# A change to a kernel

A Trainium2 kernel in raw Bass. Each change is traced through the code before it is run; then its result is given, and at the end why.

## The inputs

From the reference program:

~~~python
kernel_name = 'mk_vit_tower_d1_tok_img768_r4_c86105'
~~~

The reference program's inputs, by name, type and shape:

~~~text
x: float32 [16, 3, 64, 64]
L0_tok_W0: float32 [64, 48]
L0_tok_b0: float32 [64]
L0_tok_W1: float32 [64, 192]
L0_tok_b1: float32 [64]
L0_tok_W2: float32 [64, 768]
L0_tok_b2: float32 [64]
L0_tok_Wf: float32 [192, 192]
L0_tok_bf: float32 [192]
L0_tok_idx0: int32 [4096]
L0_tok_idx1: int32 [1024]
L0_tok_idx2: int32 [256]
L0_attn_w_qkv: float32 [576, 192]
L0_attn_g_qkv: float32 [192]
L0_attn_w_proj: float32 [192, 192]
L0_attn_g_proj: float32 [192]
L0_ffn_moe0_W1: float32 [192, 768]
L0_ffn_moe0_b1: float32 [768]
L0_ffn_moe0_W2: float32 [768, 192]
L0_ffn_moe0_b2: float32 [192]
L0_ffn_A1_W: float32 [5, 192, 768]
L0_ffn_A1_b: float32 [5, 768]
L0_ffn_A2_W: float32 [5, 768, 192]
L0_ffn_A2_b: float32 [5, 192]
L0_ffn_G_W: float32 [6, 192, 2]
L0_ffn_mids: int32 [64]
~~~

## The kernel

This version passes the check below. Parts that the changes do not touch are left out, as marked.

~~~python
import concourse.bass as bass
from concourse import mybir
from contextlib import ExitStack
F32 = mybir.dt.float32
BF16 = mybir.dt.bfloat16
I32 = mybir.dt.int32
ALU = mybir.AluOpType
ACT = mybir.ActivationFunctionType
AX = mybir.AxisListType
B = 16
N = 256
C = 192
H, D = 12, 16
NC = N // 128
KC = C // 96
G = H // 4
U = H // 2
HID = 768
NF = HID // 128
NCLS, NEXP = 6, 5
GP = 16
T1, T2 = 64, 16
P0, P1, P2 = 3, 12, 48
ZR = T1 + T2
PARTS = 6
EPS = 1e-5
MAGIC = 1.5 * 2.0 ** 23
QMAX = 127.0
def vit_tower(nc, x0, x1, x2, idx0, idx1, idx2, w0, w1, w2, b012, wf, bf, wqkv, gqkv, wproj, gproj,
              mw1, mb1, mw2, mb2, aw1, ab1, aw2, ab2, gw, out):
    ctx = ExitStack()
    with ctx:
        def sb(name, shape, dt=F32):
            return ctx.enter_context(nc.sbuf_tensor(name, shape, dt))
        def sem(name):
            return ctx.enter_context(nc.semaphore(name))
        def sems(name, n):
            return [sem(f"{name}{i}") for i in range(n)]
# ... lines 39 to 57 left out
        wp = sb("wp", [96, KC, C], BF16)
# ... lines 59 to 90 left out
        i_p = sb("i_p", [128, NC, C], BF16)
        iT_p = sb("iT_p", [96, KC, N], BF16)
# ... lines 93 to 100 left out
        hb = [sb(f"hb{i}", [128, NC, C]) for i in range(2)]
        hid = sb("hid", [128, NF, N])
        o_sb = sb("o_sb", [128, NC, C])
# ... lines 104 to 136 left out
        PS = ctx.enter_context(nc.psum_tensor("PS", [128, 8, 512], F32))
# ... lines 138 to 156 left out
        W_STEPS, T_STEPS, Z_STEPS = 12, 20, 30
# ... lines 158 to 163 left out
        f1, gelud, f2, out_done, stored = sems("f1", NF), sems("gelud", NF), sem("f2"), sems("out_done", NC), sems("stored", NC)
# ... lines 165 to 173 left out
        p_pow, p_int, p_t, p_tc, p_ps = sem("p_pow"), sem("p_int"), sem("p_t"), sem("p_tc"), sem("p_ps")
        n_steps, xn_done = sems("n_step", 5), sem("xn_done")
        n_pow, n_t, n_tc, hb_done, cls_done = sem("n_pow"), sem("n_t"), sem("n_tc"), sem("hb_done"), sem("cls_done")
# ... lines 177 to 180 left out
            def __init__(self, eng, t, loop=None):
                self.t, self.eng, self.loop = t, eng, loop
                self.seen = {}
            def __call__(self, off):
                if self.loop is None:
                    return min(self.t + off, B)
                k = self.t + off
                if k not in self.seen:
                    self.seen[k] = self.eng.snap(self.loop + k)
                return self.seen[k]
        def wait(eng, s, count, by=1):
            if isinstance(count, int):
                if count > 0:
                    eng.wait_ge(s, by * count)
            else:
                eng.wait_ge(s, count * by if by != 1 else count)
        def wait_alone(eng, s, count, by=1):
            wait(eng, s, count, by)
            eng.sem_inc(s_carrier)
        LOOP, LAST = 4, B + 1
        def steps(eng, body):
            for t in range(-1, LOOP):
                body(At(eng, t), t, t % 2)
            with eng.Fori(LOOP, B - 2, 2) as i:
                seen = {}
                for p in range(2):
                    at = At(eng, p, i)
                    at.seen = seen
                    body(at, LOOP, p)
            for t in range(B - 2, LAST + 1):
                body(At(eng, t), t, t % 2)
        def has(t):
            return 0 <= t < B, t + 1 < B, 1 <= t <= B, t >= 2
        def third_part(eng, side):
            slot = (5, 2)[side]
            return eng.tensor_tensor(stack[:, side, :, :, D * slot:D * (slot + 1)],
                                     rest[:, side, :, :].rearrange("p c (h d) -> p c h d", d=D),
                                     part2[:, side, :, :].rearrange("p c (h d) -> p c h d", d=D), ALU.subtract)
        STACK_BANK = (5, 0, 1, 2, 3, 6)
        BY_ACT = (1, 4)
        QK_BANK = (5, 7)
        PV_BANK = (6, 6, 4)
        @block.sync
        def _(sp):
# ... lines 225 to 257 left out
            sp.dma_start(gw_sb[:, :, :], gw).then_inc(s_ew, 16)
            def body(at, t, par):
                attn, front, back, ffn = has(t)
                if attn:
                    wait_alone(sp, scoresT[U - 1], at(-1))
                    wait(sp, shift_c, at(1))
                    sp.dma_start(qk[par][96:98, 0, :, :], shiftT[:, :]).then_inc(shift_rows, 16)
                if ffn:
                    img = at(-2)
                    wait_alone(sp, out_done[0], at(-1))
                    sp.dma_start(out[bass.ds(img, 1), NCLS:128, :].rearrange("a p n -> p a n"), o_sb[NCLS:128, 0:1, :])\
                      .then_inc(stored[0], 16)
                    wait_alone(sp, out_done[1], at(-1))
                    sp.dma_start(out[bass.ds(img, 1), 128:N, :].rearrange("a p n -> p a n"), o_sb[:, 1:2, :])\
                      .then_inc(stored[1], 16)
            steps(sp, body)
            sp.wait_ge(n_steps[1], B)
# ... lines 275 to 277 left out
            sp.dma_start(out.rearrange("b i n -> i b n")[0:NCLS, :, :], ocls[:, :]).then_inc(e_out, 16)
            sp.wait_ge(stored[0], 16 * B)
            sp.wait_ge(stored[1], 16 * B)
            sp.wait_ge(e_out, 16)
        @block.gpsimd
        def _(pool):
# ... lines 284 to 305 left out
            pool.wait_ge(s_g0, 16 * NC * GP)
            def body(at, t, par):
                attn, front, back, ffn = has(t)
                if front:
# ... lines 310 to 325 left out
                if front:
                    wait(pool, q_steps[7], at(2))
                    wait_alone(pool, q_t, at(1))
                    pool.tensor_scalar(i_q[:, :, :], r_q[:, :, :], -MAGIC, 1.0, ALU.add, ALU.mult).then_inc(q_int, 1)
                if back:
                    wait(pool, p_steps[7], at(0))
                    wait_alone(pool, p_t, at(-1))
                    pool.tensor_scalar(i_p[:, :, :], r_p[:, :, :], -MAGIC, 1.0, ALU.add, ALU.mult).then_inc(p_int, 1)
                if front:
                    for c in range(NC):
# ... lines 336 to 347 left out
                if back:
                    wait(pool, out_done[1], at(-2))
                    hrow = h_all[:, bass.ds(at(-1), 1), :, :].rearrange("p a c n -> p (a c) n")
                    pool.tensor_tensor(hb[1 - par][:, :, :], hrow,
                                       mb2_sb[:, :].unsqueeze(1).broadcast_to([128, NC, C]), ALU.add).then_inc(hb_done, 1)
                    wait(pool, n_tc, at(0))
                    pool.tensor_copy(clsT[:, :, :, bass.ds(at(-1), 1)].rearrange("p k i a -> p k (i a)"),
                                     xnT[1 - par][:, :, 0:NCLS]).then_inc(cls_done, 1)
            steps(pool, body)
            pool.memset(own[:, :, :], 1.0).then_inc(s_zero, 1)
# ... lines 358 to 376 left out
        def _(act):
            def body(at, t, par):
                attn, front, back, ffn = has(t)
                def gelu(f):
                    if ffn:
                        wait(act, f1[f], at(-1))
                        if f == 0:
                            wait(act, f2, at(-2))
                        nc.scalar.activation(hid[:, f, :], PS[:, 4 + f % 2, 0:N], ACT.Gelu, bias=mb1_sb[:, f:f + 1])\
                            .then_inc(gelud[f], 1)
                def exp(u):
                    if attn:
                        wait(act, scoresT[u], at(1))
                        if u == 0:
                            wait(act, pv[G - 1], at(0))
                        if u >= 4:
                            wait(act, pv[0], at(1))
                        nc.scalar.activation(probs[:, u % 4, :, :, :].rearrange("p a c n -> p (a c n)"),
                                             PS[:, 2 * (u % 2):2 * (u % 2) + 2, :].rearrange("p a n -> p (a n)"),
                                             ACT.Exp, scale=float(D) ** -0.5).then_inc(expd[u], 1)
                def out_t(g):
                    if attn:
                        wait(act, pv[g], at(1))
                        if g == 0:
                            wait(act, o_t, at(0))
                        nc.scalar.copy(oT[:, g, :], PS[:, PV_BANK[g], 0:N]).then_inc(oT_done[g], 1)
                def load_table(func):
                    nc.scalar.activation(spare[0:1, :], mb1_sb[0:1, 0:1], func, scale=0.0)
                if ffn:
                    load_table(ACT.Gelu)
                for f in range(3):
# ... lines 408 to 418 left out
                gelu(5)
                if attn:
                    wait(act, shift_t, at(1))
                    wait(act, shift_rows, at(0), 16)
# ... lines 423 to 441 left out
                if front:
# ... lines 443 to 449 left out
                    for w in BY_ACT:
                        wait(act, stk_t[w], at(2))
                        nc.scalar.copy(qk[1 - par][0:96, :, 2 * w:2 * w + 2, :].rearrange("p s h n -> p s (h n)"),
                                       PSb[0:96, STACK_BANK[w], :].rearrange("p (s n) -> p s n", s=2)).then_inc(stk_c[w], 1)
                if back:
                    wait(act, n_t, at(0))
                    wait(act, f1[NF - 1], at(-2))
                    wait(act, cls_done, at(-2))
                    nc.scalar.copy(xnT[1 - par][:, :, :].rearrange("p k n -> p (k n)"), PS[0:96, 4, :]).then_inc(n_tc, 1)
            for k in range(11):
                act.wait_ge(s_fps, k + 1)
                nrow = GP * P0 if k == 0 else 96
                nc.scalar.copy(fused[0:nrow, k, :], PS[0:nrow, k % 8, 0:C]).then_inc(s_fsb, 1)
            for k in range(8):
                act.wait_ge(s_fps, W_STEPS + k + 1)
                dst = (x2T if k < 4 else x1T)[:, :, 4 * (k % 4):4 * (k % 4) + 4, :]
                src = PS[0:96, k, :].rearrange("p (b j n) -> p j b n", b=4, j=8 if k < 4 else 2)
                nc.scalar.copy(dst, src).then_inc(s_fsb, 1)
            act.wait_ge(s_fw, 48)
            steps(act, body)
            act.wait_ge(s_const, 4)
            for a in range(NEXP):
                act.wait_ge(e_b, a + 1)
                if a < 3:
                    view = hexp[:, 3:5, :, :].rearrange("p c f (l s b) -> p c s f l b", l=3, s=2)
                    for s in range(2):
                        last = nc.scalar.activation(view[:, s, s, :, a, :], hpre[:, a % 2, :, s, :], ACT.Gelu)
                else:
                    view = hexp[:, 0:3, :, :].rearrange("p c f (l s b) -> p c l s f b", l=3, s=2)
                    for l in range(3):
# ... lines 480 to 484 left out
        def _(dve):
            V = nc.vector
# ... lines 487 to 502 left out
            for k, (a, b) in enumerate(((0, 3 * C), (3 * C, 4 * C))):
                last = V.tensor_reduce(wabs[:, k:k + 1], w_raw[:, :, a:b], AX.XY, ALU.add, apply_absolute_value=True)
            last.then_inc(s_wsum, 1)
            dve.wait_ge(s_wsum, 2)
# ... lines 507 to 512 left out
            for k, (a, b) in enumerate(((0, 3 * C), (3 * C, 4 * C))):
                V.tensor_scalar(w_rnd[:, :, a:b], w_raw[:, :, a:b], wscale[0:96, 2 + k:3 + k], MAGIC, ALU.mult, ALU.add)\
                 .then_inc(s_wt, 1)
            dve.wait_ge(s_wt, 5)
            V.tensor_scalar(w_raw[:, :, :], w_rnd[:, :, :], -MAGIC, 1.0, ALU.add, ALU.min).then_inc(s_wt, 1)
            dve.wait_ge(s_wt, 6)
            V.tensor_scalar(wq[:, :, :], w_raw[:, :, 0:3 * C], -1.0, None, ALU.max).then_inc(s_wt, 1)
            V.tensor_scalar(wp[:, :, :], w_raw[:, :, 3 * C:4 * C], -1.0, None, ALU.max).then_inc(s_wt, 1)
            dve.wait_ge(s_fps, W_STEPS)
            V.tensor_copy(zbias[:, :], PS[:, 3, 0:C]).then_inc(s_vc, 1)
            dve.wait_ge(s_pool, 3)
            for lev, n_in in enumerate((T1, T2)):
                last = V.tensor_scalar(pos[:, lev, :], pos[:, lev, :], n_in / N, 0.5 * n_in / N - 0.5, ALU.mult, ALU.add)
            last.then_inc(s_vc, 1)
            dve.wait_ge(s_vc, 3)
# ... lines 528 to 537 left out
            dve.wait_ge(s_vc, 5)
            V.tensor_scalar(hat[:, :, :], hat[:, :, :], -1.0, 1.0, ALU.mult, ALU.add).then_inc(s_bw, 1)
            dve.wait_ge(s_bw, 5)
            V.tensor_scalar(tok_in[:, :, 0:ZR], hat[:, :, :], 0.0, None, ALU.max).then_inc(s_vc, 1)
            for k in range(10):
                dve.wait_ge(s_fps, T_STEPS + k + 1)
                if k < 8:
                    V.tensor_tensor(z1[:, k, :], PS[:, k, 0:C], zbias[:, :], ALU.add).then_inc(s_zc, 1)
                else:
                    V.tensor_copy(z2[:, k - 8, :], PS[:, k - 8, 0:C]).then_inc(s_zc, 1)
            def floor(k, stp, sc):
                V.tensor_tensor(sc[:, 3, :], sc[:, 2, :], sc[:, 1, :], ALU.mult).then_inc(stp[3], 1)
                wait(dve, stp[3], k)
                V.tensor_scalar(sc[:, 3, :], sc[:, 3, :], EPS, None, ALU.max).then_inc(stp[4], 1)
            def invert(k, stp, sc):
                wait(dve, stp[4], k)
                V.reciprocal(sc[:, 4, :], sc[:, 3, :]).then_inc(stp[5], 1)
            def factors(k, stp, sc, w):
                wait(dve, stp[5], k)
                V.tensor_scalar(sc[:, 6, :], sc[:, 3, :], w, None, ALU.mult)
                V.scalar_tensor_tensor(sc[:, 5, :], sc[:, 4, :], QMAX, sc[:, 1, :], ALU.mult, ALU.mult).then_inc(stp[6], 1)
            def rounded(k, stp, sc, u, r):
                wait(dve, stp[6], k)
                for c in range(NC):
                    last = V.tensor_scalar(r[:, c, :], u[:, c, :], sc[:, 5, c:c + 1], MAGIC, ALU.mult, ALU.add)
                last.then_inc(stp[7], 1)
            def body(at, t, par):
                attn, front, back, ffn = has(t)
                def row_max(u):
                    if attn:
                        wait(dve, scores[u], at(1))
                        if u == 0:
                            wait(dve, shift_done, at(0))
                        V.tensor_reduce(negmax[:, 2 * u:2 * u + 2, :],
                                        PS[:, 2 * (u % 2):2 * (u % 2) + 2, :].rearrange("p a (c n) -> p a c n", c=NC),
                                        AX.X, ALU.max, negate=True).then_inc(maxed[u], 1)
                def copy_stack(w):
                    wait(dve, stk_t[w], at(2))
                    V.tensor_copy(qk[1 - par][0:96, :, 2 * w:2 * w + 2, :].rearrange("p s h n -> p s (h n)"),
                                  PSb[0:96, STACK_BANK[w], :].rearrange("p (s n) -> p s n", s=2)).then_inc(stk_c[w], 1)
                def less_first(c):
                    wait(dve, p1_done[c], at(2))
                    V.scalar_tensor_tensor(rest[:, :, c, :], PS[:, QK_BANK[c], 0:2 * C].rearrange("p (s n) -> p s n", s=2),
                                           sc_q[:, 6, c:c + 1], part1[:, :, c, :], ALU.mult, ALU.subtract)\
                        .then_inc(rest_done[c], 1)
                for u in range(U):
                    row_max(u)
                if attn:
                    wait(dve, maxed[U - 1], at(1))
                    wait(dve, shift_t, at(0))
                    hi = shift[:, :, 0, :].rearrange("p c h -> p h c")
                    lo = shift[:, :, 1, :].rearrange("p c h -> p h c")
                    V.tensor_copy(hi, negmax[:, :, :]).then_inc(shift_hi, 1)
                    wait(dve, shift_hi, at(1))
                    V.tensor_tensor(lo, negmax[:, :, :], hi, ALU.subtract).then_inc(shift_done, 1)
                if front:
                    hn = h_all[:, bass.ds(at(1), 1), :, :].rearrange("p a c n -> p (a c) n")
                    wait_alone(dve, h_sb, at(2))
                    for c in range(NC):
                        last = V.bn_stats(st_q[:, c, :], hn[:, c, :])
                    last.then_inc(q_steps[8], 1)
                if back:
                    wait(dve, o_t, at(0))
                    ov = PS[:, 0:2, 0:128 * G].rearrange("p c (h e) -> p c h e", e=32)
                    V.reciprocal(recip[:, :, :], ov[:, :, :, D]).then_inc(o_rec, 1)
                if front:
                    wait_alone(dve, q_steps[8], at(2))
                    for c in range(NC):
                        last = V.bn_aggr(mv_q[:, c, :], st_q[:, c, :])
                    last.then_inc(q_steps[0], 1)
                if back:
                    wait(dve, o_rec, at(0))
                    V.tensor_tensor(o[:, :, :, :], ov[:, :, :, 0:D],
                                    recip[:, :, :].unsqueeze(3).broadcast_to([128, NC, H, D]), ALU.mult).then_inc(o_sbd, 1)
                if front:
                    wait(dve, q_steps[0], at(2))
                    wait(dve, v_sb, at(1))
                    V.tensor_scalar(sc_q[:, 0, :], mv_q[:, :, 1], 1.0 + EPS, EPS * EPS, ALU.mult, ALU.add)\
                        .then_inc(q_steps[1], 1)
                    for c in range(NC):
                        last = V.scalar_tensor_tensor(u_q[:, c, :], hn[:, c, :], mv_q[:, c, 0:1], gq_sb[:, :],
                                                      ALU.subtract, ALU.mult)
                    last.then_inc(q_steps[2], 1)
                if back:
                    of = o[:, :, :, :].rearrange("p c h d -> p c (h d)")
                    wait_alone(dve, o_sbd, at(0))
# ... lines 624 to 626 left out
                if front:
                    wait(dve, q_steps[2], at(2))
                    V.tensor_reduce(sc_q[:, 2, :], u_q[:, :, :], AX.X, ALU.max, apply_absolute_value=True).then_inc(q_steps[9], 1)
                if back:
                    wait_alone(dve, p_steps[8], at(0))
                    for c in range(NC):
                        last = V.bn_aggr(mv_p[:, c, :], st_p[:, c, :])
                    last.then_inc(p_steps[9], 1)
                if front:
                    wait(dve, q_steps[9], at(2))
                    wait(dve, q_pow, at(2))
                    wait(dve, q_int, at(1))
                    floor(at(2), q_steps, sc_q)
                if back:
                    wait(dve, p_steps[9], at(0))
                    V.tensor_tensor(sc_p[:, 7, :], mv_p[:, :, 0], mv_p[:, :, 0], ALU.mult).then_inc(p_steps[0], 1)
                if front:
                    invert(at(2), q_steps, sc_q)
                if back:
                    wait(dve, p_steps[0], at(0))
                    V.scalar_tensor_tensor(sc_p[:, 0, :], sc_p[:, 7, :], EPS, mv_p[:, :, 1], ALU.add, ALU.add)\
                        .then_inc(p_steps[1], 1)
                if front:
                    factors(at(2), q_steps, sc_q, wsq[:, 0:1])
                if front:
                    rounded(at(2), q_steps, sc_q, u_q, r_q)
                if back:
                    wait(dve, p_steps[2], at(0))
                    V.tensor_reduce(sc_p[:, 2, :], u_p[:, :, :], AX.X, ALU.max, apply_absolute_value=True).then_inc(n_steps[0], 1)
                    wait(dve, n_steps[0], at(0))
                    wait(dve, p_pow, at(0))
                    wait(dve, p_int, at(-1))
                    floor(at(0), p_steps, sc_p)
                    invert(at(0), p_steps, sc_p)
                if front:
                    wait(dve, q_t, at(2))
                    wait(dve, v_ps, at(1))
                    V.tensor_copy(iT_q[:, :, :].rearrange("p k n -> p (k n)"), PSb[0:96, 7, 0:2 * N]).then_inc(q_tc, 1)
                if ffn:
                    wait(dve, f2, at(-1))
                    wait(dve, hb_done, at(-1))
                    for c in range(NC):
                        wait(dve, stored[c], at(-2), 16)
                        V.tensor_tensor(o_sb[:, c, :], PS[:, 6, C * c:C * (c + 1)], hb[par][:, c, :], ALU.add)\
                         .then_inc(out_done[c], 1)
                if back:
                    factors(at(0), p_steps, sc_p, wsq[:, 1:2])
                    rounded(at(0), p_steps, sc_p, u_p, r_p)
                if front:
                    wait(dve, p3_done[0], at(1))
                    less_first(0)
                    less_first(1)
                if back:
                    wait(dve, p_t, at(0))
                    wait(dve, p_ps, at(-1))
                    V.tensor_copy(iT_p[:, :, :].rearrange("p k n -> p (k n)"), PSb[0:96, 4, 0:2 * N]).then_inc(p_tc, 1)
                if front:
                    wait(dve, stk_t[U - 1], at(1))
                    def dup(side, part, first, last_, step):
                        src = part[:, side, :, :].rearrange("p c (h d) -> p (c h) d", d=D)
                        dst = stack[:, side, :, :, :].rearrange("p c h (s d) -> p (c h) s d", d=D)[:, :, first:last_:step, :]
                        n = len(range(first, last_, step))
                        return V.tensor_copy(dst, src.unsqueeze(2).broadcast_to([128, NC * H, n, D]))
                    dup(0, part1, 0, 3, 1)
                    dup(1, part1, 0, 1, 1)
                    dup(1, part1, 3, 6, 2)
                if back:
                    wait(dve, p_ps, at(0))
                    hr = h_all[:, bass.ds(at(-1), 1), :, :].rearrange("p a c n -> p (a c) n")
                    for c in range(NC):
                        last = V.scalar_tensor_tensor(hr[:, c, :], PS[:, 4, C * c:C * (c + 1)], sc_p[:, 6, c:c + 1],
                                                      hr[:, c, :], ALU.mult, ALU.add)
                    last.then_inc(n_steps[1], 1)
                if front:
                    wait(dve, p2_done[0], at(2))
                    wait(dve, p2_done[1], at(2))
                    third_part(V, 1).then_inc(p3_done[1], 1)
                if front:
                    dup(0, part2, 3, 5, 1)
                    dup(1, part2, 1, 5, 3).then_inc(dup_done, 1)
                if back:
                    wait_alone(dve, n_steps[1], at(0))
                    for c in range(NC):
                        last = V.bn_stats(st_n[:, c, :], hr[:, c, :])
                    last.then_inc(n_steps[3], 1)
                    wait_alone(dve, n_steps[3], at(0))
                    for c in range(NC):
                        last = V.bn_aggr(mv_n[:, c, :], st_n[:, c, :])
                    last.then_inc(n_steps[4], 1)
                    wait(dve, n_steps[4], at(0))
                    V.tensor_scalar(sc_n[:, 0, :], mv_n[:, :, 1], EPS, None, ALU.add).then_inc(n_steps[2], 1)
                if front:
                    copy_stack(0)
                if back:
                    wait(dve, n_pow, at(0))
                    wait(dve, n_t, at(-1))
                    for c in range(NC):
                        last = V.tensor_scalar(xn[:, c, :], hr[:, c, :], mv_n[:, c, 0:1], sc_n[:, 1, c:c + 1],
                                               ALU.subtract, ALU.mult)
                    last.then_inc(xn_done, 1)
                if front:
                    for w in range(1, U):
                        if w not in BY_ACT:
                            copy_stack(w)
            steps(dve, body)
            dve.wait_ge(e_h, 1)
            dve.wait_ge(s_const, 3)
            V.tensor_tensor(logit[:, :, :], PS[0:NCLS * B, 7, 0:2 * NCLS].rearrange("p (i e) -> p e i", e=2), own[:, :, :],
                            ALU.mult).then_inc(e_gate, 1)
            dve.wait_ge(e_gate, 1)
            V.tensor_reduce(gate[:, 0:2], logit[:, :, :], AX.X, ALU.add).then_inc(e_gate, 1)
            dve.wait_ge(e_gate, 2)
            V.tensor_reduce(gate[:, 2:3], gate[:, 0:2], AX.X, ALU.max).then_inc(e_gate, 1)
            dve.wait_ge(e_gate, 3)
            V.tensor_scalar(gate[:, 3:5], gate[:, 0:2], gate[:, 2:3], None, ALU.subtract).then_inc(e_gate, 1)
            def expert_bias(a):
                dve.wait_ge(e_h, a + 2)
                if a >= 2:
                    dve.wait_ge(e_g, a - 1)
                pair = 2 * (a % 3)
                for half in range(2):
                    src = PS[:, pair + half, 0:3 * NCLS * B]
                    if a < 3:
                        src = src.rearrange("p (f l s b) -> p f l s b", f=3, l=3, s=2)[:, :, a, :, :]
                        n = 2
                    else:
                        src = src.rearrange("p (f l s b) -> p f l s b", f=3, l=3, s=2)[:, :, :, a - 3, :]
                        n = 3
                    bias = ab1_sb[:, a, 3 * half:3 * half + 3].unsqueeze(2).unsqueeze(3).broadcast_to([128, 3, n, B])
                    last = V.tensor_tensor(hpre[:, a % 2, 3 * half:3 * half + 3, 0:n, :], src, bias, ALU.add)
                last.then_inc(e_b, 1)
            dve.wait_ge(pv[G - 1], B)
            for a in range(NEXP):
                expert_bias(a)
            dve.wait_ge(e_gate, 5)
            V.tensor_reduce(gate[:, 5:6], gate[:, 3:5], AX.X, ALU.add).then_inc(e_gate, 1)
            dve.wait_ge(e_gate, 6)
            V.reciprocal(gate[:, 6:7], gate[:, 5:6]).then_inc(e_gate, 1)
# ... lines 765 to 770 left out
            dve.wait_ge(e_gate, 10)
            V.tensor_reduce(gate[:, 12:13], gate[:, 10:12], AX.X, ALU.add).then_inc(e_gate, 1)
            dve.wait_ge(e_gate, 11)
            V.tensor_scalar(gate[:, 12:13], gate[:, 12:13], 1e-6, None, ALU.max).then_inc(e_gate, 1)
# ... lines 775 to 780 left out
            dve.wait_ge(e_h, NEXP + 2)
            V.scalar_tensor_tensor(ocls[:, :], PS[0:NCLS * B, 6, 0:C], gate[:, 14:15], hcls[:, :], ALU.mult, ALU.add)\
             .then_inc(e_fin, 1)
            dve.wait_ge(e_fin, 1)
            dve.wait_ge(e_h, NEXP + 3)
            V.scalar_tensor_tensor(ocls[:, :], PS[0:NCLS * B, 7, 0:C], gate[:, 15:16], ocls[:, :], ALU.mult, ALU.add)\
             .then_inc(e_fin, 1)
        @block.tensor
        def _(pe):
            T = nc.tensor
            def mm(o_, l, r, first=True, final=True):
                return T.matmul(o_, l, r, start=first, stop=final)
            pe.wait_ge(s_tw, 96)
            for k in range(11):
                if k >= 8:
                    pe.wait_ge(s_fsb, k - 7)
                if k == 0:
                    mm(PS[0:GP * P0, 0, 0:C], w0_sb[:, :], wf_sb[:, 0, :]).then_inc(s_fps, 1)
                elif k < 3:
                    mm(PS[0:96, k, 0:C], w1_sb[:, 96 * (k - 1):96 * k], wf_sb[:, 1, :]).then_inc(s_fps, 1)
                else:
                    mm(PS[0:96, k % 8, 0:C], w2_sb[:, 96 * (k - 3):96 * (k - 2)], wf_sb[:, 2, :]).then_inc(s_fps, 1)
            pe.wait_ge(s_bw, 3)
            pe.wait_ge(s_fsb, 4)
            for lev in range(3):
                mm(PS[:, 3, 0:C], b012_wide[:, lev, :], wf_sb[:, lev, :], lev == 0, False)
            mm(PS[:, 3, 0:C], ones[0:1, :], bf_sb[:, :], False, True).then_inc(s_fps, 1)
            pe.wait_ge(s_wsum, 1)
            pe.wait_ge(s_fsb, 8)
            mm(PS[:, 7, 0:2], ones[0:96, :], wabs[:, :]).then_inc(s_wsum, 1)
            pe.wait_ge(s_id, 2)
            pe.wait_ge(s_fsb, 11)
            pe.wait_ge(s_vc, 2)
            for k in range(8):
                src = pat2 if k < 4 else pat1
                if k % 4 == 0:
                    pe.wait_ge(s_pat, 1 + k // 4)
# ... lines 818 to 823 left out
            for k in range(10):
# ... lines 825 to 828 left out
                if k < 8:
                    for jh in range(2):
                        last = mm(PS[:, k, 0:C], x1T[:, jh, 2 * k:2 * k + 2, :].rearrange("p b n -> p (b n)"), fused[:, 1 + jh, :],
                                  jh == 0, jh == 1)
                else:
                    e = k - 8
                    for j8 in range(8):
                        last = mm(PS[:, e, 0:C], x2T[:, j8, 8 * e:8 * e + 8, :].rearrange("p b n -> p (b n)"), fused[:, 3 + j8, :],
                                  j8 == 0, j8 == 7)
                last.then_inc(s_fps, 1)
# ... lines 839 to 842 left out
            def body(at, t, par):
                attn, front, back, ffn = has(t)
                def score(u):
                    if attn:
                        wait(pe, stk_c[u], at(1))
                        if u < 2:
                            for w in (1 + 2 * u, 2 + 2 * u):
                                wait(pe, stk_c[w], at(1))
                        else:
                            wait(pe, maxed[u - 2], at(1))
                        for hh in range(2):
                            for c in range(NC):
                                last = mm(PS[:, 2 * (u % 2) + hh, N * c:N * (c + 1)],
                                          qk[par][0:96, 0, 2 * u + hh, 128 * c:128 * (c + 1)],
                                          qk[par][0:96, 1, 2 * u + hh, :])
                        last.then_inc(scores[u], 1)
                def score_t(u):
                    if attn:
                        if u < 2:
                            wait(pe, maxed[4 + u], at(1))
                            if u == 0 and back:
                                wait(pe, o_sbd, at(0))
                        else:
                            wait(pe, expd[u - 2], at(1))
                        if u == 0:
                            wait(pe, shift_rows, at(1), 16)
                        for hh in range(2):
                            for c in range(NC):
                                last = mm(PS[:, 2 * (u % 2) + hh, N * c:N * (c + 1)],
                                          qk[par][:, 1, 2 * u + hh, 128 * c:128 * (c + 1)],
                                          qk[par][:, 0, 2 * u + hh, :])
                        last.then_inc(scoresT[u], 1)
                def weighted(g):
                    if attn:
                        wait(pe, expd[2 * g], at(1))
                        wait(pe, expd[2 * g + 1], at(1))
                        if g == 0:
                            wait(pe, v_sb, at(1))
                            if ffn:
                                wait(pe, out_done[0], at(-1))
                                wait(pe, out_done[1], at(-1))
                            else:
                                wait(pe, oT_done[G - 1], at(0))
                                wait(pe, stk_c[5], at(1))
                        elif g == 1:
                            wait(pe, oT_done[0], at(1))
                        elif back:
                            wait(pe, n_steps[1], at(0))
                        for c in range(NC):
                            for j in range(4):
                                last = mm(PS[32 * j:32 * (j + 1), PV_BANK[g], 0:N], vals[:, c, 4 * g + j, :],
                                          probs[:, (2 * g + j // 2) % 4, j % 2, c, :], c == 0, c == NC - 1)
                        last.then_inc(pv[g], 1)
                def hidden(f):
                    if ffn:
                        if f == 0:
                            wait(pe, n_tc, at(-1))
                        elif f == 1:
                            wait(pe, stk_c[0], at(1))
                        else:
                            wait(pe, gelud[f - 2], at(-1))
                        for k in range(KC):
                            last = mm(PS[:, 4 + f % 2, 0:N], mw1_sb[:, k, 128 * f:128 * (f + 1)], xnT[par][:, k, :],
                                      k == 0, k == KC - 1)
                        last.then_inc(f1[f], 1)
                def outputs_by_token():
                    if back:
                        for g in range(G):
                            wait(pe, oT_done[g], at(0))
                        if attn:
                            wait(pe, maxed[4], at(1))
                        else:
                            wait(pe, expd[4], at(0))
                        for c in range(NC):
                            for g in range(G):
                                last = T.transpose(PS[:, c, 128 * g:128 * (g + 1)], oT[:, g, 128 * c:128 * (c + 1)], ident[:, :])
                        last.then_inc(o_t, 1)
                def ffn_out(c, first, last_):
                    for f in range(first, last_):
                        last = mm(PS[:, 6, C * c:C * (c + 1)], hid[:, f, 128 * c:128 * (c + 1)], mw2_sb[:, f, :],
                                  f == 0, f == NF - 1)
                    return last
                def transpose_ints(bank, ints, done):
                    for k in range(KC):
                        for c in range(NC):
                            last = T.transpose(PSb[0:96, bank, N * k + 128 * c:N * k + 128 * (c + 1)],
                                               ints[:, c, 96 * k:96 * (k + 1)], identb[:, :])
                    last.then_inc(done, 1)
                def transpose_shift():
                    if attn:
                        wait(pe, shift_done, at(1))
                        if front:
                            wait(pe, h_sb, at(2))
                        else:
                            wait(pe, v_sb, at(1))
                        for c in range(NC):
                            last = T.transpose(PSb[0:2 * H, 7, 128 * c:128 * (c + 1)],
                                               shift[:, c, :, :].rearrange("p r h -> p (r h)"), identb[:, :])
                        last.then_inc(shift_t, 1)
                if not attn:
                    outputs_by_token()
                score(0)
                score(1)
                hidden(0)
                hidden(1)
                if front:
                    wait(pe, tok_ready, at(2))
                    wait(pe, v_sb, at(1))
                    for c in range(NC):
                        last = T.transpose(PS[:, 7, 128 * c:128 * (c + 1)], tok_in[:, c, :], ident[:, :])
                    last.then_inc(tok_t, 1)
                score(2)
                hidden(2)
                score(3)
                hidden(3)
                score(4)
                hidden(4)
                score(5)
                if front:
                    wait(pe, tok_c, at(2))
                    for c in range(NC):
                        last = mm(PS[:, 7, C * c:C * (c + 1)], tok_inT[:, 128 * c:128 * (c + 1)],
                                  zall[:, bass.ds(at(1), 1), :].rearrange("p a n -> p (a n)"))
                    last.then_inc(h_ps, 1)
                hidden(5)
                if attn:
                    outputs_by_token()
                transpose_shift()
                if ffn:
                    wait(pe, oT_done[1], at(0))
                    if attn:
                        wait(pe, stk_c[5], at(1))
                    for f in range(NF):
                        wait(pe, gelud[f], at(-1))
                    ffn_out(0, 0, NF)
                    ffn_out(1, 0, 2)
                score_t(0)
                score_t(1)
                if ffn:
                    ffn_out(1, 2, 4)
                score_t(2)
                if ffn:
                    ffn_out(1, 4, 5)
                if front:
                    wait(pe, q_int, at(2))
                    if attn:
                        wait(pe, shift_c, at(1))
                    else:
                        wait(pe, h_sb, at(2))
                    transpose_ints(7, i_q, q_t)
                if ffn:
                    ffn_out(1, 5, NF).then_inc(f2, 1)
                score_t(3)
                if front:
                    wait(pe, q_tc, at(2))
                    if ffn:
                        wait(pe, gelud[5], at(-1))
                    elif attn:
                        wait(pe, stk_c[0], at(1))
                    for c in range(NC):
                        for k in range(KC):
                            last = mm(PS[:, QK_BANK[c], 0:2 * C], iT_q[:, k, 128 * c:128 * (c + 1)], wq[:, k, 0:2 * C],
                                      k == 0, k == KC - 1)
                        last.then_inc(qk_ps[c], 1)
                weighted(0)
                score_t(4)
                if back:
                    wait(pe, p_int, at(0))
                    if ffn:
                        wait(pe, gelud[4], at(-1))
                    transpose_ints(4, i_p, p_t)
                score_t(5)
                if back:
                    wait(pe, p_tc, at(0))
                    for c in range(NC):
                        for k in range(KC):
                            last = mm(PS[:, 4, C * c:C * (c + 1)], iT_p[:, k, 128 * c:128 * (c + 1)], wp[:, k, :],
                                      k == 0, k == KC - 1)
                    last.then_inc(p_ps, 1)
                weighted(1)
                if front:
                    wait(pe, rest_done[1], at(2))
                    for c in range(NC):
                        for k in range(KC):
                            last = mm(PS[:, 7, C * c:C * (c + 1)], iT_q[:, k, 128 * c:128 * (c + 1)], wq[:, k, 2 * C:3 * C],
                                      k == 0, k == KC - 1)
                    last.then_inc(v_ps, 1)
                weighted(2)
                if front:
                    wait(pe, p3_done[0], at(2))
                    wait(pe, p3_done[1], at(2))
                    wait(pe, dup_done, at(2))
                    for w in range(U):
                        if w == 0:
                            wait(pe, rest_done[0], at(2))
                        elif attn:
                            wait(pe, expd[4 + (w - 1) // 2] if w < 5 else oT_done[1], at(1))
                        for side in range(2):
                            for hh in range(2):
                                for c in range(NC):
                                    col = (4 * side + 2 * hh + c) * 128
                                    last = T.transpose(PSb[0:96, STACK_BANK[w], col:col + 128], stack[:, side, c, 2 * w + hh, :],
                                                       identb[:, :])
                        last.then_inc(stk_t[w], 1)
                if back:
                    wait(pe, xn_done, at(0))
                    if attn:
                        wait(pe, oT_done[G - 1], at(1))
                    for k in range(KC):
                        for c in range(NC):
                            last = T.transpose(PS[0:96, 4, N * k + 128 * c:N * k + 128 * (c + 1)],
# ... lines 1054 to 1059 left out
            tok = clsT[:, :, :, :].rearrange("p k i b -> p k (i b)")
            for k in range(KC):
                last = mm(PS[0:NCLS * B, 7, 0:2 * NCLS], tok[:, k, :], gw_sb[:, k, :], k == 0, k == KC - 1)
            last.then_inc(e_h, 1)
            def bias_rows(e, first, final):
                return mm(PS[0:NCLS * B, 6 + e, 0:C], sel[:, e, :, :].rearrange("p i b -> p (i b)"), ab2_sb[:, :], first, final)
            for a in range(NEXP):
                if a >= 3:
                    pe.wait_ge(e_b, a - 2)
                if a == 2:
                    pe.wait_ge(gelud[NF - 1], B)
                for f in range(NF):
                    for k in range(KC):
                        last = mm(PS[:, 2 * (a % 3) + f // 3, NCLS * B * (f % 3):NCLS * B * (f % 3 + 1)],
                                  aw1_sb[:, a, k, 128 * f:128 * (f + 1)], tok[:, k, :], k == 0, k == KC - 1)
                last.then_inc(e_h, 1)
            pe.wait_ge(s_const, 3)
            pe.wait_ge(out_done[1], B)
            pe.wait_ge(e_g, 3)
            bias_rows(0, True, False)
            for c in (3, 4):
                for f in range(NF):
                    last = mm(PS[0:NCLS * B, 6, 0:C], hexp[:, c, f, :], aw2_sb[:, c, f, :], False, c == 4 and f == NF - 1)
            last.then_inc(e_h, 1)
            pe.wait_ge(e_g, 5)
            pe.wait_ge(e_gate, 1)
            bias_rows(1, True, False)
            for f in range(NF):
                for c in range(3):
                    last = mm(PS[2 * B * c:2 * B * (c + 1), 7, 0:C], hexp[:, c, f, 2 * B * c:2 * B * (c + 1)], aw2_sb[:, c, f, :],
                              False, f == NF - 1)
            last.then_inc(e_h, 1)
def kernel(**inputs):
# ... lines 1093 to 1096 left out
    def patches(p):
        n = 64 // p
        return a["x"].reshape(B, 3, n, p, n, p).transpose(2, 4, 0, 3, 5, 1).reshape(n * n, B * p * p * 3)
    def chunks(w, rows):
        w = w.reshape(w.shape[:-2] + (w.shape[-2] // rows, rows, w.shape[-1]))
        return np.moveaxis(w, -2, 0)
# ... lines 1103 to 1120 left out
    for name, v in ins.items():
        v = np.ascontiguousarray(v)
        arrays[f"in_{name}"] = v
        args.append(nc.dram_tensor(f"in_{name}", v.shape, mybir.dt.from_np(v.dtype), kind="ExternalInput").ap())
    args.append(nc.dram_tensor("out_0", (B, N, C), F32, kind="ExternalOutput").ap())
# ... lines 1126 to 1129 left out
~~~

## The check

Each version is built for the chip and then run in the instruction-level simulator with its race detector on. The run must end, and the outputs must be finite and agree with the reference within bounds. A version can fail by a data race, a semaphore race, a deadlock, NaN or inf, wrong values, a read of memory that it has not written, or a refusal by the build. The simulator fills memory that was never written with NaN and refuses most reads of bytes that still belong to an earlier tile.

## Change 1, to the kernel above

~~~diff
--- before.py
+++ after.py
@@ -571,6 +571,14 @@
                         V.tensor_reduce(negmax[:, 2 * u:2 * u + 2, :],
                                         PS[:, 2 * (u % 2):2 * (u % 2) + 2, :].rearrange("p a (c n) -> p a c n", c=NC),
                                         AX.X, ALU.max, negate=True).then_inc(maxed[u], 1)
+                def ffn_rows():
+                    if ffn:
+                        wait(dve, f2, at(-1))
+                        wait(dve, hb_done, at(-1))
+                        for c in range(NC):
+                            wait(dve, stored[c], at(-2), 16)
+                            V.tensor_tensor(o_sb[:, c, :], PS[:, 6, C * c:C * (c + 1)], hb[par][:, c, :], ALU.add)\
+                             .then_inc(out_done[c], 1)
                 def copy_stack(w):
                     wait(dve, stk_t[w], at(2))
                     V.tensor_copy(qk[1 - par][0:96, :, 2 * w:2 * w + 2, :].rearrange("p s h n -> p s (h n)"),
@@ -662,13 +670,8 @@
                     wait(dve, q_t, at(2))
                     wait(dve, v_ps, at(1))
                     V.tensor_copy(iT_q[:, :, :].rearrange("p k n -> p (k n)"), PSb[0:96, 7, 0:2 * N]).then_inc(q_tc, 1)
-                if ffn:
-                    wait(dve, f2, at(-1))
-                    wait(dve, hb_done, at(-1))
-                    for c in range(NC):
-                        wait(dve, stored[c], at(-2), 16)
-                        V.tensor_tensor(o_sb[:, c, :], PS[:, 6, C * c:C * (c + 1)], hb[par][:, c, :], ALU.add)\
-                         .then_inc(out_done[c], 1)
+                if attn:
+                    ffn_rows()
                 if back:
                     factors(at(0), p_steps, sc_p, wsq[:, 1:2])
                     rounded(at(0), p_steps, sc_p, u_p, r_p)
@@ -728,6 +731,8 @@
                     for w in range(1, U):
                         if w not in BY_ACT:
                             copy_stack(w)
+                if not attn:
+                    ffn_rows()
             steps(dve, body)
             dve.wait_ge(e_h, 1)
             dve.wait_ge(s_const, 3)
@@ -928,6 +933,20 @@
                             last = T.transpose(PSb[0:96, bank, N * k + 128 * c:N * k + 128 * (c + 1)],
                                                ints[:, c, 96 * k:96 * (k + 1)], identb[:, :])
                     last.then_inc(done, 1)
+                def projection_in():
+                    if back:
+                        wait(pe, p_int, at(0))
+                        if ffn:
+                            wait(pe, gelud[4], at(-1))
+                        transpose_ints(4, i_p, p_t)
+                def projection():
+                    if back:
+                        wait(pe, p_tc, at(0))
+                        for c in range(NC):
+                            for k in range(KC):
+                                last = mm(PS[:, 4, C * c:C * (c + 1)], iT_p[:, k, 128 * c:128 * (c + 1)], wp[:, k, :],
+                                          k == 0, k == KC - 1)
+                        last.then_inc(p_ps, 1)
                 def transpose_shift():
                     if attn:
                         wait(pe, shift_done, at(1))
@@ -968,6 +987,9 @@
                 if attn:
                     outputs_by_token()
                 transpose_shift()
+                if not attn:
+                    projection_in()
+                    projection()
                 if ffn:
                     wait(pe, oT_done[1], at(0))
                     if attn:
@@ -1006,19 +1028,11 @@
                         last.then_inc(qk_ps[c], 1)
                 weighted(0)
                 score_t(4)
-                if back:
-                    wait(pe, p_int, at(0))
-                    if ffn:
-                        wait(pe, gelud[4], at(-1))
-                    transpose_ints(4, i_p, p_t)
+                if attn:
+                    projection_in()
                 score_t(5)
-                if back:
-                    wait(pe, p_tc, at(0))
-                    for c in range(NC):
-                        for k in range(KC):
-                            last = mm(PS[:, 4, C * c:C * (c + 1)], iT_p[:, k, 128 * c:128 * (c + 1)], wp[:, k, :],
-                                      k == 0, k == KC - 1)
-                    last.then_inc(p_ps, 1)
+                if attn:
+                    projection()
                 weighted(1)
                 if front:
                     wait(pe, rest_done[1], at(2))
~~~

### Trace

1. Hunks in the diff's order.
 - DVE: a helper `ffn_rows()` is defined. It reads `PS[:, 6, ...]` and `hb[par]`, writes `o_sb`, waits on `f2`, `hb_done` and `stored[c]`, and increments `out_done[c]`.
 - DVE: the inline block before `factors(at(0), p_steps, ...)` becomes `if attn: ffn_rows()`.
 - DVE: `if not attn: ffn_rows()` is added at the end of `body`.
 - PE: helpers `projection_in()` (bank 4, `p_int`, `gelud[4]`, `p_t`) and `projection()` (bank 4, `iT_p`, `wp`, `p_tc`, `p_ps`) are defined.
 - PE: both are called under `if not attn` after `transpose_shift()`, before `ffn_out`.
 - PE: the old places now call them under `if attn`.

2. Which trips change. `has(t)` gives `attn` for 0..15, `front` up to 14, `back` for 1..16 and `ffn` from 2. Without `attn` there are t=-1 (no `back`, no `ffn`: the new calls do nothing), t=16 (`back` and `ffn`) and t=17 (`ffn` only). The Fori trips have `attn` true, so their order is the old one. Only t=16 and t=17 can differ, and at t=17 DVE has nothing but `ffn_rows`. The real change is t=16.

3. Does PE at t=16 deadlock? PE runs `outputs_by_token()`, `hidden(0..5)`, then waits `p_int` 16 and `gelud[4]` 15. `p_int` needs `p_steps[7]` 16 from DVE's `rounded`. In the old order DVE waited on `f2` 15 before that, which would have formed a cycle with PE's new order. Now DVE skips `ffn_rows` there and proceeds to `rounded`. Pool's `i_p` also waits `p_t` 15, from t=15. DVE then waits `p_t` 16, increments `p_tc`, PE projects, and DVE waits `p_ps` 16. PE's `ffn_out` then waits `oT_done[1]` 16 and `gelud[f]` 15, which no later DVE work holds. The producers of `p_steps[2]`, `p_pow` and `n_pow` are on omitted lines. On the printed lines there is no cycle.

4. Is bank 4 safe in the earlier place? At t=16 `hidden(0)`, `(2)` and `(4)` write bank 4, and gelu 4 is its last reader. `wait(pe, gelud[4], at(-1))` asks for 15, which is gelu's count at t=16 (`ffn` starts at t=2, so the count is t-1). ACT's gelu 5 may still run, but it reads bank 5. `transpose_ints` writes bank 4, DVE copies it and increments `p_tc`, and `projection` waits for that before overwriting. DVE's `hr` read of bank 4 precedes `xn_done`, which PE awaits before the xn transposes. This closes.

5. `iT_p` and `i_p`: DVE's copy keeps `wait(dve, p_ps, at(-1))` and Pool keeps `p_t` at(-1). Both operands are the same tiles as before. Closed.

6. `ffn_rows` at t=16, its inputs: `f2` 15, `hb_done` 15, `stored[c]` 16·14. `hb[par]` is `hb[0]`, written by Pool at t=15. Pool at t=16 writes `hb[1]`, whose last reader was DVE at t=15, and it waits `out_done[1]` 14. At t=17 Pool writes no `hb`. SP waits `out_done[c]` 15 before it stores. Closed.

7. Accumulation in bank 6 at t=16: `ffn_out(0, 0, NF)` finishes its group before `ffn_out(1, 0, 2)` starts, and no `weighted` intervenes. The Trainium skill's PSUM page says a starting matmul clears written bits over the whole bank, not data, so the finished group 0 keeps its values. Closed.

8. What orders the next write of bank 6 after the t=16 read by `ffn_rows`? The next writer is PE at t=17: `ffn_out(0, 0, NF)` with output `PS[:, 6, ...]`. Its waits are `wait(pe, oT_done[1], at(0))`, asking for 16 and long met, and `wait(pe, gelud[f], at(-1))`, asking for 16. The `stk_c[5]` wait is only under `attn`. PE's only printed waits on `out_done` inside `body` are in `weighted(0)`, under `attn`, so t=16 and t=17 do not execute them.

9. Could an indirect chain supply that order? `gelud[f]` 16 comes from ACT at t=17, which waits `f1[f]` 16 and, for f=0, `f2` at(-2)=15, a PE count. `f1[0]` 16 follows `hidden(0)`, which waits `n_tc` 16. `n_tc` 16 is ACT's copy after `n_t` 16. `n_t` 16 follows PE's `wait(pe, xn_done, at(0))`, asking for 16. DVE increments `xn_done` to 16 and only afterwards, at the end of the body, runs `ffn_rows`. So the chain reaches DVE at a point before the read.

10. How was it ordered before? In the old body the `o_sb` additions preceded `factors` and hence `p_steps[7]`, `p_int` and `xn_done` at t=16. DVE's later chain does stand behind the additions. The Trainium skill says Vector's queue is strict FIFO and gives a flush between operations, so the `xn_done` instruction came after the bank 6 reads. Moving the reads past it removes that edge.

11. Remaining routes: Pool's `cls_done` waits `n_tc`, not `out_done`. SP's stores feed `stored`, which only DVE and SP's end wait on. The epilogue's `pe.wait_ge(out_done[1], B)` comes after t=17's writes. The omitted ACT lines 408–418 and PE lines 1054–1059 are not shown, but the printed `gelu` and `ffn_out` waits carry no such edge.

12. The unordered pair in real numbers: DVE at t=16 reads columns 0..383 of bank 6 (image 14) after `f2` 15, while PE at t=17 writes those same columns for image 15. In practice six hidden groups and their gelus separate them in time, so values likely come out right. Still no semaphore orders them, and the PSUM page makes a TensorE write against a VectorE read of one bank and quadrant a collision.

13. Semaphore side effect: PE's `f2` increment to 16 at t=17 is likewise not ordered after DVE's wait for 15. That increment is issued only with the last `ffn_out` matmul, later than the first write of bank 6, so the memory conflict is met first.

14. Weighing: the projection's move closes at bank 4, and the deadlock question closes because `ffn_rows` moved too. The missing edge on bank 6 between t=16 and t=17 holds on every schedule. The forecast is a data race on PSUM bank 6, with a semaphore race on `f2` as the second candidate.

Verdict before the run: it fails with a data race (chance of passing: 8 in 100).

### Result

The version failed with a data race.

~~~text
PsumBankConflict: PSUM bank conflict (core 0): PE WRITE(PS) and the earlier DVE READ(PS) both use PSUM bank 6, partitions 0-31, and nothing orders them: the earlier instruction is DVE instruction #1064 and engine PE is only synchronized with DVE instructions through #1062.
Prior Instruction I-2470 : DVE TensorTensor wait:S[stored1]>=224 out=[dt.float32@o_sb_set+192:[[384, 128], [1, 192]]] in=[dt.float32@PS_set+3264:[[4096, 128], [1, 192]], dt.float32@hb0_set+192:[[384, 128], [1, 192]]] op=AluOpType.add  update:S[out_done1]++1
Current Instruction I-4678 :  PE Matmult wait:S[gelud5]>=16 out=[dt.float32@PS_set+3072:[[4096, 128], [1, 192]]] in=[dt.float32@mw2_sb_set:[[1152, 128], [1, 192]], dt.float32@hid_set:[[1536, 128], [1, 128]]] start_tensor_calc=True stop_tensor_calc=False tile_size=(128, 128) tile_position=(0, 0) 
~~~

## Trying a fix

Step 8 found this: DVE #1064 (I-2470, `stored1` 224) is trip 16's read; PE's I-4678 (`gelud5` 16) is trip 17's first `ffn_out`, ordered only through #1062. PE needs `out_done` 15 before that write; waiting there keeps both moves.

~~~diff
--- before.py
+++ after.py
@@ -995,4 +995,7 @@
                     if attn:
                         wait(pe, stk_c[5], at(1))
+                    else:
+                        wait(pe, out_done[0], at(-2))
+                        wait(pe, out_done[1], at(-2))
                     for f in range(NF):
                         wait(pe, gelud[f], at(-1))
~~~

At t=17 both waits ask for 15, reached by DVE's t=16 reads; at t=16 they ask for 14, from t=15. Those reads need only `f2` 15, so no cycle forms. The sixteenth `f2` increment now follows DVE's wait for 15. The remaining risk is Pool's `hb_done` 16, no longer behind DVE's later wait for 15; it still follows Pool's own counted increments, so it should be safe. A pass is likely. Chance of passing: 88 in 100.

The patched version passed the check.

The run confirms that the waits close the reported conflict and that the feared `hb_done` race does not occur; the patched version was not run on a chip. The patch cures the fault and keeps both moves. "Those reads need only `f2` 15" is false: they also wait for `hb_done` 15 and `stored[c]` 224. Both counts are reached in trip 15, and the pass shows that no cycle forms.

## Why change 1 failed

A write to a PSUM bank has to be ordered after another engine's earlier reads of the same bank and 32-partition quadrant, whatever the columns. The message names such a pair that nothing orders, and the Trainium skill's PSUM page says that such accesses, if they overlap in time, raise an error and mostly spoil the read. Before the change the reads stood ahead of `factors`, and so ahead of `xn_done`; in trip 16 they now come after it. A chip's output could be wrong; this was not run on one.

The trace in hindsight. The forecast was right, by the right cause. Steps 8 and 9 decided it, and they hold.

Step 12's columns 0..383 cover all of the write at t=17; the reported pair is its first part, 0..191, against the c=1 read, 192..383. Its "values likely come out right" is a guess that no run tested.

Steps 3 and 11 leaned on left-out lines. The failing run reached t=17, which settles step 3's doubt for t=16, and its message shows that the lines step 11 could not see held no such order.

Step 13's `f2` increment to 16 is not a fault, so step 14's second candidate falls away. PE makes that increment after its own increment to 15, which DVE's wait counted, and that order is enough. In the patched version it also comes after the wait, through `out_done` 15.

To carry over. When a read moves later in an engine's body, past a semaphore increment that ordered other engines after it, trace the next writer of its bytes, and in PSUM another engine's next access, read or write, to its bank and quadrant, in the same trip or a later one. Do this above all in the last trips, where guarded waits such as those under `attn` are skipped.
